# A change to a kernel

A Trainium2 kernel in raw Bass. Each change is traced through the code before it is run; then its result is given, and at the end why.

## The inputs

From the reference program:

~~~python
kernel_name = 'mk_seq_postln_d1_jaxref_r8_88e634'
~~~

The reference program's inputs, by name, type and shape:

~~~text
L0_attn_hidden_states: float32 [4, 512, 256]
L0_attn_Wq: float32 [256, 256]
L0_attn_Wk: float32 [256, 256]
L0_attn_Wv: float32 [256, 256]
L0_attn_Wb: float32 [256, 8]
L0_attn_conv_q: float32 [256, 4]
L0_attn_conv_k: float32 [256, 4]
L0_attn_conv_v: float32 [256, 4]
L0_attn_norm_w: float32 [32]
L0_attn_Wo: float32 [256, 256]
L0_ffn_Wr: float32 [256, 8]
L0_ffn_Wg: float32 [8, 256, 176]
L0_ffn_Wu: float32 [8, 256, 176]
L0_ffn_Wd: float32 [8, 176, 256]
~~~

## The kernel

This version passes the check below. Parts that the changes do not touch are left out, as marked.

~~~python
from contextlib import ExitStack
import concourse.bass as bass
from concourse import mybir
F32 = mybir.dt.float32
F32R = mybir.dt.float32r
I32 = mybir.dt.int32
ALU = mybir.AluOpType
ACT = mybir.ActivationFunctionType
AX = mybir.AxisListType
P = 128
B, T, D = 4, 512, 256
H, DH, TAPS = 8, 32, 4
HG, HL = 2, 4
C = 32
NC = T // C
G = HG * NC
KT = D // P
TT = T // P
E, I, TOP = 8, 176, 2
F = E * I
FT = F // P
BANK = 512
L2_EPS, RMS_EPS, LN_EPS = 1e-6, 1e-5, 1e-5
MAGIC = float(0x5F3759DF)
HT_CHUNKS = [(0, 4), (4, 8), (8, FT)]
NHT = len(HT_CHUNKS)
STEPS = TT * E + 4
DVE_PREPARE, DVE_MIX, DVE_EXPERTS = 28, 117, 25
def wide(ap):
    return ap.bitcast(F32)
def blocks(ap):
    return ap.rearrange("p (g i) -> p g i", i=C)
def along(ap, n):
    return ap.unsqueeze(2).broadcast_to((ap.shape[0], ap.shape[1], n))
def build(nc, x, wq, wk, wv, wb, cq, ck, cv, norm_w, wo, wr, wg, wu, wd, out):
    ctx = ExitStack()
    FIRST, LAST = 0, B - 1
    def sb(name, shape, dt=F32):
        return ctx.enter_context(nc.sbuf_tensor(name, shape, dt))
    def sem(name):
        return ctx.enter_context(nc.semaphore(name))
    with ctx:
# ... lines 43 to 47 left out
        wd_hi, wd_lo = (sb(f"wd_{s}", [P, FT, D], F32R) for s in ("hi", "lo"))
        taps = sb("taps", [P, 3, HG, TAPS])
        norm_col = sb("norm_col", [P, 1])
        wr_raw = sb("wr_raw", [P, KT, E])
        wb_raw = sb("wb_raw", [P, KT, E])
        ident = sb("ident", [P, P])
        eye = sb("eye", [P, C])
        causal = sb("causal", [P, C])
        before = sb("before", [P, E, E])
        xT_hi, xT_lo = (sb(f"xT_{s}", [P, KT, T], F32R) for s in ("hi", "lo"))
        y = sb("y", [P, 3, HG * T])
        tok = sb("tok", [P, 3, G * C])
        big = sb("big", [P, 2 * G * C])
        bd1 = sb("bd1", [P, G, HL, C])
        bd2 = sb("bd2", [P, G, HL, C])
        zb = sb("zb", [P, G * C])
        R = sb("R", [P, G, 2 * C])
        A = sb("A", [P, C * C])
        X = sb("X", [P, C * C])
# ... lines 67 to 71 left out
        x2 = sb("x2", [P, TT, D])
        stats, mv = sb("stats", [P, TT, 6]), sb("mv", [P, TT, 2])
        x2T_hi, x2T_lo = (sb(f"x2T_{s}", [P, KT, T], F32R) for s in ("hi", "lo"))
        lg, pr = sb("lg", [P, TT, E]), sb("pr", [P, TT, E])
        rank, cw = sb("rank", [P, TT, E]), sb("cw", [P, TT, E])
        row = sb("row", [P, 4, TT])
        sg = sb("sg", [P, 2, I])
        h = sb("h", [P, F])
        hT_hi, hT_lo = (sb(f"hT_{s}", [P, 2, 4, P], F32R) for s in ("hi", "lo"))
# ... lines 81 to 87 left out
        kn, TTr, Mx, QeT = (tok[:, 0, :] for _ in range(4))
        qn, Qe = (tok[:, 1, :] for _ in range(2))
        knf, pt = (tok[:, 2, :] for _ in range(2))
        Mt, otok, of = (zb[:] for _ in range(3))
        Y = zb[:, 0:256]
        pair, tie = (zb[:, j * TT * E * E:(j + 1) * TT * E * E].rearrange("p (t e f) -> p t e f", t=TT, e=E) for j in range(2))
        rhs1 = big[:].rearrange("p (g n) -> p g n", n=2 * C)
        prod = big[:]
        Nst, PU = (big[:, j * G * C:(j + 1) * G * C].rearrange("p (g n) -> p g n", n=C) for j in range(2))
        on, sqo = big[:, 0:G * C], big[:, G * C:2 * G * C]
        x1 = big[:, 0:TT * D].rearrange("p (t n) -> p t n", t=TT)
        WU = R
        S = A[:].rearrange("p (r c n) -> p r c n", r=HG, c=NC)
        of_hi, of_lo = (w[:].rearrange("p k t -> p (k t)") for w in (xT_hi, xT_lo))
        yout = x2
        wb_wide = A[:, 0:KT * P].rearrange("p (k n) -> p k n", k=KT)
        def pieces():
            for e in range(E):
                yield gu_hi[:, :, e, :], gu_lo[:, :, e, :], (wg[e], wu[e]), KT
            for f in range(0, FT, 2):
                n = min(2, FT - f)
                yield wd_hi[:, f:f + n, :], wd_lo[:, f:f + n, :], wd.rearrange("e i n -> (e i) n")[f * P:(f + n) * P, :], n
        PIECES = list(pieces())
        slots = [h[:, k * KT * 2 * I:(k + 1) * KT * 2 * I] for k in range(2)]
        def slot(j):
            hi = PIECES[j][0]
            n = hi.shape[1] * hi.shape[2]
            return slots[j % 2][:, 0:n].rearrange("p (t n) -> p t n", t=hi.shape[1])
        def loaded(j):
            return 16 * sum(2 if i < E else 1 for i in range(j % 2, j + 1, 2))
        BETWEEN = [range(0, 2), range(2, 6), range(6, 10), range(10, 14)]
        def earlier(b, k):
            return not isinstance(b, int) or b >= k
        TRANSPOSE_AT = {4: (0, 0), 7: (0, 1), 1: (1, 2)}
        DOWN_AT = {5: (0, 0), 0: (1, 1), 2: (1, 2)}
        def due(table, n):
            t, e = divmod(n, E)
            if e in table and 0 <= t - table[e][0] < TT:
                return t - table[e][0], table[e][1]
            return None
        pa = ctx.enter_context(nc.psum_tensor("pa", [P, 4, BANK], F32))
        pg = [ctx.enter_context(nc.psum_tensor(f"pg{i}", [P, BANK], F32)) for i in range(2)]
        ph = ctx.enter_context(nc.psum_tensor("ph", [P, BANK], F32))
        py = ctx.enter_context(nc.psum_tensor("py", [P, BANK], F32))
        paf = pa[:].rearrange("p r n -> p (r n)")
        pa64 = paf.rearrange("p (g n) -> p g n", n=2 * C)
        names = """ld_x ld_res ld_small ld_w ld_slot0 ld_slot1 st_out
            const_ok split_ok stage_free zero_ok
            xT_ready xT_hi_done xT_lo_done proj_ready tap_done proj_free th_done silu_done tok_done
            sq_done rs_done norm_done bdKt_done knf_done rhs1_done bdK_done mm1_done pt_done A_done
            bdP_done inv_done mul_done TT_done bdT_done mm2_done wu_done mm4_done m_done n_done
            mm3_done qe_done pu_done mt_done bdM_done qet_done bdQe_done s_done rec_done o_ready
            otok_done sqo_done ro_done on_done of_done of_hi_done of_lo_done wo_ready x1_done pm_done down_done x2_done
            x2T_ready x2T_hi_done x2T_lo_done lg_ready lm_done exp_done cw_done
            gu_ready silu2_done h_done hT_ready hT_hi_done hT_lo_done y1_done out_ok
            dve_p dve_a dve_m pool_a""".split()
        s = {n: sem(n) for n in names}
        def steps(step, first, last):
            if step:
                for n in range(first, last):
                    step(n)
# ... lines 149 to 152 left out
            def load_x(b):
                if b is not FIRST:
                    sp.wait_ge(s["rs_done"], b)
                sp.dma_start(xin[:], x[bass.ds(b, 1), :, :].rearrange("o (t p) n -> p (o t) n", p=P)).then_inc(s["ld_x"], 16)
            def load_res(b):
                if b is not LAST:
                    sp.wait_ge(s["tok_done"], 3 * (b + 2))
                else:
                    sp.wait_ge(s["x1_done"], b)
                sp.dma_start(xres[:], x[bass.ds(b, 1), :, :].rearrange("o (t p) n -> p (o t) n", p=P)).then_inc(s["ld_res"], 16)
            def store(b):
                sp.wait_ge(s["out_ok"], (b + 1))
                sp.dma_start(out[bass.ds(b, 1), :, :].rearrange("o (t p) n -> p (o t) n", p=P), yout[:]).then_inc(s["st_out"], 16)
# ... lines 166 to 199 left out
        def _(pe):
            def three(dst, a_hi, a_lo, b_hi, b_lo, first, last):
                pe.matmul(dst, a_hi, b_hi, start=first, stop=False)
                pe.matmul(dst, a_hi, b_lo, start=False, stop=False)
                return pe.matmul(dst, a_lo, b_hi, start=False, stop=last)
            def x_transposes(b):
                pe.wait_ge(s["ld_x"], 16 * (b + 1))
                if b is not FIRST:
                    pe.wait_ge(s["proj_free"], 7 * b)
                if earlier(b, 2):
                    pe.wait_ge(s["cw_done"], b - 1)
                for k in range(KT):
                    for t in range(TT):
                        last = pe.transpose(pa[:, k, t * P:(t + 1) * P], xin[:, t, k * P:(k + 1) * P], ident[:])
                    last.then_inc(s["xT_ready"], 1)
# ... lines 215 to 228 left out
            def gram(b):
                if b is not LAST:
                    pe.wait_ge(s["proj_free"], 7 * (b + 2))
                else:
                    pe.wait_ge(s["cw_done"], b)
                pe.wait_ge(s["rhs1_done"], b + 1)
                pe.wait_ge(s["bdK_done"], b + 1)
                for g in range(G):
                    last = pe.matmul(pa64[:, g, :], bd1[:, g, :, :].rearrange("p h i -> p (h i)"), rhs1[:, g, :], start=True, stop=True)
                last.then_inc(s["mm1_done"], 1)
            def solve(b):
                pe.wait_ge(s["norm_done"], 4 * (b + 1))
                pe.wait_ge(s["A_done"], b + 1)
                pe.wait_ge(s["pt_done"], b + 1)
                pe.wait_ge(s["bdT_done"], b + 1)
                for r in range(4):
                    for g in range(8 * r, 8 * r + 8):
                        last = pe.matmul(pa64[:, g, :], bd1[:, g, :, :].rearrange("p h i -> p (h i)"), R[:, g, :], start=True, stop=True)
                    last.then_inc(s["mm2_done"], 1)
                pe.wait_ge(s["bdKt_done"], b + 1)
                for r in range(4):
                    pe.wait_ge(s["wu_done"], 4 * b + r + 1)
                    for g in range(8 * r, 8 * r + 8):
                        last = pe.matmul(pa64[:, g, :], bd2[:, g, :, :].rearrange("p h i -> p (h i)"), WU[:, g, :], start=True, stop=True)
                    last.then_inc(s["mm4_done"], 1)
                pe.wait_ge(s["bdP_done"], b + 1)
                for r in range(4):
                    pe.wait_ge(s["m_done"], 4 * b + r + 1)
                    pe.wait_ge(s["n_done"], 4 * b + r + 1)
                    for g in range(8 * r, 8 * r + 8):
                        last = pe.matmul(pa64[:, g, :], bd2[:, g, :, :].rearrange("p h i -> p (h i)"), WU[:, g, :], start=True, stop=True)
                    last.then_inc(s["mm3_done"], 1)
            def recurrence(b, step):
                pe.wait_ge(s["qe_done"], 4 * (b + 1))
                pe.wait_ge(s["pu_done"], 4 * (b + 1))
                pe.wait_ge(s["bdM_done"], b + 1)
                for c in range(1, NC - 1):
                    pe.wait_ge(s["s_done"], (NC - 1) * b + c)
                    for hg in range(HG):
                        at = (c % 2) * HG * C + hg * C
                        last = pe.matmul(pa[:, 0, at:at + C], bd1[:, hg * NC + c, :, :].rearrange("p h i -> p (h i)"), S[:, hg, c, :], start=True, stop=True)
                    last.then_inc(s["rec_done"], 1)
                    step(c)
            def outputs(b):
                pe.wait_ge(s["bdQe_done"], b + 1)
                pe.wait_ge(s["s_done"], (NC - 1) * (b + 1))
                for hg in range(HG):
                    for c in range(NC):
                        last = pe.matmul(pa[:, 2 + hg, c * C:(c + 1) * C], bd2[:, hg * NC + c, :, :].rearrange("p h i -> p (h i)"), S[:, hg, c, :], start=True, stop=True)
                    last.then_inc(s["o_ready"], 1)
            def out_projection(b):
                pe.wait_ge(s["otok_done"], HG * (b + 1))
                pe.wait_ge(s["of_lo_done"], b + 1)
                for t in range(TT):
                    for hg in range(HG):
                        at = hg * T + t * P
                        last = three(pa[:, t, 0:D], of_hi[:, at:at + P], of_lo[:, at:at + P], wo_hi[:, hg, :], wo_lo[:, hg, :], hg == 0, hg == HG - 1)
                    last.then_inc(s["wo_ready"], 1)
            def router(b):
                pe.wait_ge(s["x2_done"], b + 1)
                for k in range(KT):
                    for t in range(TT):
                        last = pe.transpose(pa[:, k, t * P:(t + 1) * P], x2[:, t, k * P:(k + 1) * P], ident[:])
                    last.then_inc(s["x2T_ready"], 1)
                pe.wait_ge(s["x2T_lo_done"], KT * (b + 1))
                for t in range(TT):
                    for k in range(KT):
                        a, c = (w[:, k, t * P:(t + 1) * P] for w in (x2T_hi, x2T_lo))
                        last = three(pa[:, 2, t * E:(t + 1) * E], a, c, wr_hi[:, k, :], wr_lo[:, k, :], k == 0, k == KT - 1)
                last.then_inc(s["lg_ready"], 1)
            def transposes(m, t, j):
                f0, f1 = HT_CHUNKS[j]
                if t or j:
                    pe.wait_ge(s["hT_lo_done"], NHT * (TT * m + t) + j)
                pe.wait_ge(s["h_done"], TT * E * m + t * E + (f1 * P - 1) // I + 1)
                for f in range(f0, f1):
                    last = pe.transpose(ph[:, (f - f0) * P:(f - f0 + 1) * P], h[:, f * P:(f + 1) * P], ident[:])
                last.then_inc(s["hT_ready"], 1)
            def down(m, t, j):
                if j == 0 and t:
                    pe.wait_ge(s["y1_done"], TT * m + t)
                pe.wait_ge(s["hT_lo_done"], NHT * (TT * m + t) + j + 1)
                at = (NHT * t + j) % 2
                f0, f1 = HT_CHUNKS[j]
                for f in range(f0, f1):
                    last = three(py[:, 0:D], hT_hi[:, at, f - f0, :], hT_lo[:, at, f - f0, :], wd_hi[:, f, :], wd_lo[:, f, :], f == 0, f == FT - 1)
                last.then_inc(s["down_done"], 1)
# ... lines 316 to 328 left out
            def body(b, prepares, step):
                if prepares:
                    x_transposes(b + 1)
                    projections(b + 1)
                steps(step, 0, 2)
                gram(b)
                steps(step, 2, 18)
                solve(b)
                recurrence(b, lambda c: steps(step, 17 + c, 18 + c) if c < 11 else None)
                outputs(b)
                steps(step, 28, STEPS)
                out_projection(b)
                router(b)
# ... lines 342 to 353 left out
        def _(act):
            def spread(dst, src, done):
                for q in range(HL):
                    rows = slice(q * C, q * C + C)
                    last = act.activation(dst[rows, :, q, :], blocks(src[rows]), ACT.Copy)
                last.then_inc(done, 1)
            def x_split(b):
                if earlier(b, 2):
                    act.wait_ge(s["wo_ready"], TT * (b - 1))
                for k in range(KT):
                    act.wait_ge(s["xT_ready"], KT * b + k + 1)
                    act.activation(xT_hi[:, k, :], pa[:, k, :], ACT.Copy).then_inc(s["xT_hi_done"], 1)
            def taps_and_silu(b):
                act.wait_ge(s["proj_free"], 7 * b + 1)
                act.activation(blocks_of_beta(th), btr.rearrange("p (c r) -> p r c", r=C)[:, 0:HG, :], ACT.Tanh, scale=0.5).then_inc(s["th_done"], 1)
                for j in range(3):
                    for hg in range(HG):
                        n = HG * j + hg
                        act.wait_ge(s["proj_ready"], 7 * b + n + 2)
                        act.activation(y[:, j, hg * T:(hg + 1) * T], pa[:, (n + 3) % 4, :], ACT.Copy,
                                       scale=taps[:, j, hg, TAPS - 1:TAPS]).then_inc(s["tap_done"], 1)
                    if j:
                        silu(b, j - 1)
                silu(b, 2)
            def squares(b):
                for j in range(2):
                    act.wait_ge(s["tok_done"], 3 * b + j + 1)
                    act.activation(sq[:, j * 1024:(j + 1) * 1024], tok[:, j, :], ACT.Square).then_inc(s["sq_done"], 1)
            def silu(b, j):
                act.wait_ge(s["proj_free"], 7 * b + 1 + HG * (j + 1))
                act.activation(y[:, j, :], y[:, j, :], ACT.Silu).then_inc(s["silu_done"], 1)
            def spread_k(b):
                act.wait_ge(s["knf_done"], b + 1)
                spread(bd1, knf, s["bdK_done"])
            def spread_k_tokens(b):
                act.wait_ge(s["norm_done"], 4 * b + 1)
                spread(bd2, kn, s["bdKt_done"])
            def take_p(b):
                act.wait_ge(s["A_done"], b + 1)
                act.activation(blocks(pt), pa64[:, :, C:2 * C], ACT.Copy).then_inc(s["pt_done"], 1)
            def take_solved(b):
                act.wait_ge(s["TT_done"], b + 1)
                spread(bd1, TTr, s["bdT_done"])
                for r in range(4):
                    act.wait_ge(s["mm2_done"], 4 * b + r + 1)
                    act.activation(WU[:, 8 * r:8 * r + 8, :], pa64[:, 8 * r:8 * r + 8, :], ACT.Copy).then_inc(s["wu_done"], 1)
                for r in range(4):
                    act.wait_ge(s["m_done"], 4 * b + r + 1)
                    act.activation(Nst[:, 8 * r:8 * r + 8, :], pa64[:, 8 * r:8 * r + 8, C:2 * C], ACT.Copy).then_inc(s["n_done"], 1)
                act.wait_ge(s["mm4_done"], 4 * (b + 1))
                act.wait_ge(s["pm_done"], b + 1)
                spread(bd2, pt, s["bdP_done"])
                act.wait_ge(s["mt_done"], b + 1)
                spread(bd1, Mt, s["bdM_done"])
                for r in range(4):
                    act.wait_ge(s["qe_done"], 4 * b + r + 1)
                    act.activation(PU[:, 8 * r:8 * r + 8, :], pa64[:, 8 * r:8 * r + 8, C:2 * C], ACT.Copy).then_inc(s["pu_done"], 1)
                act.wait_ge(s["qet_done"], b + 1)
                spread(bd2, QeT, s["bdQe_done"])
            def normalise_o(b):
                act.wait_ge(s["otok_done"], HG * (b + 1))
                act.activation(sqo, otok, ACT.Square).then_inc(s["sqo_done"], 1)
            def take_of(b):
                act.wait_ge(s["of_done"], b + 1)
                act.activation(of_hi, of, ACT.Copy).then_inc(s["of_hi_done"], 1)
            def x2_split(b):
                if b is not FIRST:
                    act.wait_ge(s["gu_ready"], TT * E * b)
                for k in range(KT):
                    act.wait_ge(s["x2T_ready"], KT * b + k + 1)
                    act.activation(x2T_hi[:, k, :], pa[:, k, :], ACT.Copy).then_inc(s["x2T_hi_done"], 1)
                act.wait_ge(s["lm_done"], b + 1)
                act.activation(pr[:], lg[:], ACT.Exp).then_inc(s["exp_done"], 1)
# ... lines 427 to 441 left out
            def blocks_of_beta(ap):
                return ap[:].rearrange("p (r c) -> p r c", r=HG)
            act.wait_ge(s["zero_ok"], 1)
            def high_parts(part):
                for j in BETWEEN[part]:
                    act.wait_ge(s[f"ld_slot{j % 2}"], loaded(j))
                    act.activation(PIECES[j][0], slot(j), ACT.Copy).then_inc(s["mul_done"], 1)
            def body(b, prepares, step):
                if prepares:
                    x_split(b + 1)
                spread_k(b)
                if prepares:
                    taps_and_silu(b + 1)
                spread_k_tokens(b)
                steps(step, 0, 2)
                take_p(b)
                steps(step, 2, 18)
                if step is None:
                    high_parts(1)
                    high_parts(2)
                take_solved(b)
                steps(step, 18, 28)
                if prepares:
                    squares(b + 1)
                if step is None:
                    high_parts(3)
                normalise_o(b)
                steps(step, 28, STEPS)
                take_of(b)
                x2_split(b)
# ... lines 472 to 482 left out
        def _(pool):
            def normalise(b):
                k_rs, q_rs = rs[:, 0:G], rs[:, G:2 * G]
                pool.wait_ge(s["rs_done"], b + 1)
                pool.tensor_tensor(blocks(kn), blocks(tok[:, 0, :]), along(k_rs, C), ALU.mult).then_inc(s["norm_done"], 1)
                pool.wait_ge(s["norm_done"], 4 * b + 1)
                pool.tensor_tensor(R[:, :, 0:C], blocks(kn), along(nbeta[:], C), ALU.mult).then_inc(s["norm_done"], 1)
                pool.tensor_tensor(blocks(qn), blocks(tok[:, 1, :]), along(q_rs, C), ALU.mult).then_inc(s["norm_done"], 1)
                pool.wait_ge(s["tok_done"], 3 * (b + 1))
                pool.tensor_tensor(R[:, :, C:2 * C], blocks(tok[:, 2, :]), along(beta[:], C), ALU.mult).then_inc(s["norm_done"], 1)
            def mask_p(b):
                pool.wait_ge(s["pt_done"], b + 1)
                pool.tensor_tensor(blocks(pt), blocks(pt), causal[:].unsqueeze(1).broadcast_to((P, G, C)), ALU.mult).then_inc(s["pm_done"], 1)
            def normalise_o(b):
                pool.wait_ge(s["ro_done"], b + 1)
                pool.tensor_tensor(blocks(on), blocks(otok), along(ro[:], C), ALU.mult).then_inc(s["on_done"], 1)
                pool.wait_ge(s["of_hi_done"], b + 1)
                pool.tensor_tensor(of_lo, of, wide(of_hi), ALU.subtract).then_inc(s["of_lo_done"], 1)
            own = [0]
            def settled(ins):
                own[0] += 1
                ins.then_inc(s["pool_a"], 1)
                pool.wait_ge(s["pool_a"], own[0])
# ... lines 506 to 511 left out
            settled(pool.memset(before[:], 1.0))
            pool.affine_select(out=before[:], in_=before[:], compare_op=ALU.is_gt, fill=0.0, base=0, pattern=[[1, E], [-1, E]], channel_multiplier=0).then_inc(s["const_ok"], 1)
            def low_parts(part):
                for j in BETWEEN[part]:
                    pool.wait_ge(s["mul_done"], j + 1)
                    pool.tensor_tensor(PIECES[j][1], slot(j), wide(PIECES[j][0]), ALU.subtract).then_inc(s["stage_free"], 1)
            def body(b, prepares, first=False):
                mask_p(b)
                if first:
                    low_parts(1)
                    low_parts(2)
                    low_parts(3)
                normalise_o(b)
                if prepares:
                    normalise(b + 1)
# ... lines 527 to 533 left out
        def _(dve):
            class Own:
                def __init__(self, semaphore, per_batch):
                    self.sem, self.per, self.n, self.b = semaphore, per_batch, 0, 0
                def begin(self, b, n=0):
                    self.b, self.n = b, n
                def __call__(self, ins):
                    self.n += 1
                    ins.then_inc(self.sem, 1)
                    return self.n
                def wait(self, k=None):
                    dve.wait_ge(self.sem, self.per * self.b + (self.n if k is None else k))
# ... lines 546 to 560 left out
            def moments(o, st, m, var):
                o(dve.tensor_tensor(m[:, :, 0], st[:, :, 1], st[:, :, 4], ALU.add))
                o(dve.tensor_tensor(m[:, :, 1], st[:, :, 1], st[:, :, 4], ALU.subtract))
                o(dve.tensor_tensor(var, st[:, :, 2], st[:, :, 5], ALU.add))
                o.wait()
                o(dve.tensor_scalar(var, var, 1.0 / D, LN_EPS, ALU.mult, ALU.add))
                o(dve.scalar_tensor_tensor(m[:, :, 1], m[:, :, 1], 0.25, m[:, :, 1], ALU.mult, ALU.mult))
                o(dve.tensor_scalar(m[:, :, 0], m[:, :, 0], 0.5, None, ALU.mult))
                o.wait()
                o(dve.tensor_tensor(var, var, m[:, :, 1], ALU.add))
                o.wait()
            def x_split(b):
                own_p.begin(b)
                for k in range(KT):
                    dve.wait_ge(s["xT_hi_done"], KT * b + k + 1)
                    dve.tensor_tensor(xT_lo[:, k, :], pa[:, k, :], wide(xT_hi[:, k, :]), ALU.subtract).then_inc(s["xT_lo_done"], 1)
            def convolve(b):
                dve.wait_ge(s["proj_ready"], 7 * b + 1)
                dve.transpose(btr, pa[:, 2, :]).then_inc(s["proj_free"], 1)
                for j in range(3):
                    last = [0, 0]
                    for shift in range(1, TAPS):
                        for hg in range(HG):
                            n = HG * j + hg
                            if shift == 1:
                                dve.wait_ge(s["tap_done"], 6 * b + n + 1)
                            else:
                                own_p.wait(last[hg])
                            at = y[:, j, hg * T + shift:(hg + 1) * T]
                            ins = dve.scalar_tensor_tensor(at, pa[:, (n + 3) % 4, 0:T - shift], taps[:, j, hg, TAPS - 1 - shift:TAPS - shift], at, ALU.mult, ALU.add)
                            if shift == TAPS - 1:
                                ins.then_inc(s["proj_free"], 1)
                            else:
                                last[hg] = own_p(ins)
                    if j == 0:
                        dve.wait_ge(s["th_done"], b + 1)
                        own_p(dve.tensor_scalar(beta[:], th[:], 0.5, 0.5, ALU.mult, ALU.add))
                        own_p(dve.tensor_scalar(nbeta[:], th[:], -0.5, -0.5, ALU.mult, ALU.add))
            def norms(b):
                if earlier(b, 1):
                    dve.wait_ge(s["bdQe_done"], b)
                for j in range(3):
                    to_tokens(b, j)
                for j in range(2):
                    dve.wait_ge(s["sq_done"], 2 * b + j + 1)
                    k = own_p(dve.tensor_reduce(ss[:, j * G:(j + 1) * G], blocks(sq[:, j * 1024:(j + 1) * 1024]), AX.X, ALU.add))
                own_p.wait()
                own_p(dve.tensor_scalar(ss[:], ss[:], L2_EPS, None, ALU.add))
                own_p.wait()
                rsqrt(own_p, ss[:], ri[:], rt[:], rs[:])
                dve.tensor_scalar(rs[:, G:2 * G], rs[:, G:2 * G], float(DH) ** -0.5, None, ALU.mult).then_inc(s["rs_done"], 1)
                assert own_p.n == DVE_PREPARE, own_p.n
            def to_tokens(b, j):
                dve.wait_ge(s["silu_done"], 3 * b + j + 1)
                dve.transpose(tok[:, j, :], y[:, j, :]).then_inc(s["tok_done"], 1)
            def k_to_channels(b):
                own.begin(b)
                dve.wait_ge(s["norm_done"], 4 * (b + 1))
                dve.transpose(knf, kn).then_inc(s["knf_done"], 1)
            def to_channels(b):
                own(dve.transpose(rhs1[:, :, 0:C], R[:, :, 0:C]))
                dve.transpose(rhs1[:, :, C:2 * C], blocks(qn)).then_inc(s["rhs1_done"], 1)
            A3, X3 = (m[:].rearrange("p (i j) -> p i j", j=C) for m in (A, X))
            def cube(at, rows, size):
                return prod[:, at:at + rows * size * size].rearrange("p (i c j) -> p i c j", c=size, j=size)
            def Y3(k, size):
                return Y[:, k * size * size:(k + 1) * size * size].rearrange("p (i j) -> p i j", j=size)
            def invert(b, step):
# ... lines 629 to 655 left out
                                own(dve.tensor_reduce(o3, cube(k * each, rows, size), AX.X, ALU.add))
                    size *= 2
                own.wait()
                dve.wait_ge(s["bdKt_done"], b + 1)
                dve.transpose(blocks(TTr).rearrange("p g i -> p i g"), X3[:]).then_inc(s["TT_done"], 1)
            def take_m(b):
                for r in range(4):
                    dve.wait_ge(s["mm4_done"], 4 * b + r + 1)
                    gs = slice(8 * r, 8 * r + 8)
                    dve.tensor_tensor(blocks(Mx)[:, gs, :], pa64[:, gs, 0:C], eye[:].unsqueeze(1).broadcast_to((P, 8, C)), ALU.add).then_inc(s["m_done"], 1)
                dve.wait_ge(s["m_done"], 4 * (b + 1))
                dve.transpose(Mt, Mx).then_inc(s["mt_done"], 1)
            def recurrence(b, step):
                for r in range(4):
                    dve.wait_ge(s["mm3_done"], 4 * b + r + 1)
                    gs = slice(8 * r, 8 * r + 8)
                    dve.tensor_tensor(blocks(Qe)[:, gs, :], pa64[:, gs, 0:C], blocks(qn)[:, gs, :], ALU.add).then_inc(s["qe_done"], 1)
                dve.wait_ge(s["qe_done"], 4 * (b + 1))
                dve.transpose(QeT, Qe).then_inc(s["qet_done"], 1)
                N4 = Nst.rearrange("p (r c) n -> p r c n", r=HG)
                own(dve.memset(S[:, :, 0, :], 0.0))
                dve.wait_ge(s["n_done"], 4 * (b + 1))
                own.wait()
                dve.tensor_copy(S[:, :, 1, :], N4[:, :, 0, :]).then_inc(s["s_done"], 1)
                for c in range(1, NC - 1):
                    dve.wait_ge(s["rec_done"], (NC - 2) * b + c)
                    at = (c % 2) * HG * C
                    dve.tensor_tensor(S[:, :, c + 1, :], pa[:, 0, at:at + HG * C].rearrange("p (r n) -> p r n", r=HG), N4[:, :, c, :], ALU.add).then_inc(s["s_done"], 1)
                    step(c)
            def take_output(b):
                for hg in range(HG):
                    dve.wait_ge(s["o_ready"], HG * b + hg + 1)
                    dve.wait_ge(s["pu_done"], 4 * (b + 1))
                    gs = slice(hg * NC, (hg + 1) * NC)
                    dve.tensor_tensor(blocks(otok)[:, gs, :], pa[:, 2 + hg, :].rearrange("p (c n) -> p c n", n=C), PU[:, gs, :], ALU.add).then_inc(s["otok_done"], 1)
            def normalise_o(b):
                dve.wait_ge(s["sqo_done"], b + 1)
                own(dve.tensor_reduce(so[:, 0:G], blocks(sqo), AX.X, ALU.add))
                own.wait()
                own(dve.tensor_scalar(so[:, 0:G], so[:, 0:G], 1.0 / DH, RMS_EPS, ALU.mult, ALU.add))
                own.wait()
                rsqrt(own, so[:, 0:G], io[:, 0:G], to[:, 0:G], ro[:, 0:G])
                dve.tensor_copy(to[:, 0:1], so[:, 0:1]).then_inc(s["ro_done"], 1)
            def o_to_channels(b):
                dve.wait_ge(s["on_done"], b + 1)
                dve.transpose(of, on).then_inc(s["of_done"], 1)
# ... lines 702 to 773 left out
                    dve.tensor_tensor(hT_lo[:, k % 2, 0:f1 - f0, :], ph[:, 0:(f1 - f0) * P].rearrange("p (f n) -> p f n", n=P), wide(hT_hi[:, k % 2, 0:f1 - f0, :]), ALU.subtract).then_inc(s["hT_lo_done"], 1)
# ... lines 775 to 818 left out
            def body(b, prepares, step):
                k_to_channels(b)
                if prepares:
                    x_split(b + 1)
                to_channels(b)
                if prepares:
                    convolve(b + 1)
                steps(step, 0, 2)
                place = iter(range(2, 18))
                def within_inversion():
                    n = next(place, None)
                    if step and n is not None:
                        step(n)
                invert(b, within_inversion)
                for n in place:
                    steps(step, n, n + 1)
                take_m(b)
                recurrence(b, lambda c: steps(step, 17 + c, 18 + c) if c < 11 else None)
                if prepares:
                    norms(b + 1)
                take_output(b)
                normalise_o(b)
                steps(step, 28, STEPS)
                o_to_channels(b)
                if step is None:
                    dve.wait_ge(s["stage_free"], len(PIECES))
                    dve.tensor_copy(rs2[:, 0:1], va2[:, 0:1]).then_inc(s["split_ok"], 1)
                layer_norm(b)
                route(b)
# ... lines 848 to 858 left out
NAMES = ["hidden_states", "Wq", "Wk", "Wv", "Wb", "conv_q", "conv_k", "conv_v", "norm_w", "Wo"]
_INS = [f"L0_attn_{n}" for n in NAMES] + [f"L0_ffn_{n}" for n in ("Wr", "Wg", "Wu", "Wd")]
def kernel(**inputs):
    import numpy as np
    import concourse.bacc as bacc
    from concourse.bass_utils import run_bass_kernel_spmd
    nc = bacc.Bacc("TRN2", target_bir_lowering=False, num_devices=1)
    arrays, args = {}, []
    for name in _INS:
        a = np.ascontiguousarray(inputs[name])
        arrays[f"in_{name}"] = a
        args.append(nc.dram_tensor(f"in_{name}", a.shape, mybir.dt.from_np(a.dtype), kind="ExternalInput").ap())
    args.append(nc.dram_tensor("out_x", (B, T, D), F32, kind="ExternalOutput").ap())
# ... lines 872 to 874 left out
~~~

## The check

Each version is built for the chip and then run in the instruction-level simulator with its race detector on. The run must end, and the outputs must be finite and agree with the reference within bounds. A version can fail by a data race, a semaphore race, a deadlock, NaN or inf, wrong values, a read of memory that it has not written, or a refusal by the build. The simulator fills memory that was never written with NaN and refuses most reads of bytes that still belong to an earlier tile. The race detector takes semaphore waits and drains, with what follows from them, as order. Queue order serves between TensorE's matmuls and transposes, except in the row-tile case below; on another engine it does not order a compute instruction's write after an earlier compute instruction's read, whatever the distance. It also counts as data races, when nothing orders them, two engines on one PSUM bank and 32-partition quadrant, reads included; two matmuls from different row tiles of one tiling mode into one bank and quadrant; and two Pool instructions in which different Q7 cores both read or both write the same 16 partitions, the cores being counted from each operand's start partition. A wait on an engine's compute instruction covers its earlier compute instructions. Most reads of SBUF or PSUM bytes last written under another tensor's name are refused, padding included.

## Change 1, to the kernel above

~~~diff
--- before.py
+++ after.py
@@ -3,6 +3,7 @@
 from concourse import mybir
 F32 = mybir.dt.float32
 F32R = mybir.dt.float32r
+F16 = mybir.dt.float16
 I32 = mybir.dt.int32
 ALU = mybir.AluOpType
 ACT = mybir.ActivationFunctionType
@@ -25,7 +26,7 @@
 HT_CHUNKS = [(0, 4), (4, 8), (8, FT)]
 NHT = len(HT_CHUNKS)
 STEPS = TT * E + 4
-DVE_PREPARE, DVE_MIX, DVE_EXPERTS = 28, 117, 25
+DVE_PREPARE, DVE_MIX, DVE_EXPERTS = 28, 147, 25
 def wide(ap):
     return ap.bitcast(F32)
 def blocks(ap):
@@ -48,8 +49,6 @@
         wd_hi, wd_lo = (sb(f"wd_{s}", [P, FT, D], F32R) for s in ("hi", "lo"))
         taps = sb("taps", [P, 3, HG, TAPS])
         norm_col = sb("norm_col", [P, 1])
-        wr_raw = sb("wr_raw", [P, KT, E])
-        wb_raw = sb("wb_raw", [P, KT, E])
         ident = sb("ident", [P, P])
         eye = sb("eye", [P, C])
         causal = sb("causal", [P, C])
@@ -58,8 +57,9 @@
         y = sb("y", [P, 3, HG * T])
         tok = sb("tok", [P, 3, G * C])
         big = sb("big", [P, 2 * G * C])
-        bd1 = sb("bd1", [P, G, HL, C])
-        bd2 = sb("bd2", [P, G, HL, C])
+        bd1, bd2 = (sb(f"bd{j}", [P, 2, G, HL, C], F16) for j in (1, 2))
+        halves = [sb(f"halves{j}", [P, 2, G * C], F16) for j in range(2)]
+        R_h = sb("R_h", [P, 2, G, 2 * C], F16)
         zb = sb("zb", [P, G * C])
         R = sb("R", [P, G, 2 * C])
         A = sb("A", [P, C * C])
@@ -72,9 +72,7 @@
         x2 = sb("x2", [P, TT, D])
         stats, mv = sb("stats", [P, TT, 6]), sb("mv", [P, TT, 2])
         x2T_hi, x2T_lo = (sb(f"x2T_{s}", [P, KT, T], F32R) for s in ("hi", "lo"))
-        lg, pr = sb("lg", [P, TT, E]), sb("pr", [P, TT, E])
-        rank, cw = sb("rank", [P, TT, E]), sb("cw", [P, TT, E])
-        row = sb("row", [P, 4, TT])
+        cw = sb("cw", [P, TT, E])
         sg = sb("sg", [P, 2, I])
         h = sb("h", [P, F])
         hT_hi, hT_lo = (sb(f"hT_{s}", [P, 2, 4, P], F32R) for s in ("hi", "lo"))
@@ -93,11 +91,16 @@
         pair, tie = (zb[:, j * TT * E * E:(j + 1) * TT * E * E].rearrange("p (t e f) -> p t e f", t=TT, e=E) for j in range(2))
         rhs1 = big[:].rearrange("p (g n) -> p g n", n=2 * C)
         prod = big[:]
+        wr_raw, wb_raw = (zb[:, j * KT * E:(j + 1) * KT * E].rearrange("p (k e) -> p k e", e=E) for j in range(2))
+        S_new = zb[:, 0:HG * C].rearrange("p (r n) -> p r n", r=HG)
+        lg, pr, rank = (zb[:, 2 * TT * E * E + j * TT * E:2 * TT * E * E + (j + 1) * TT * E].rearrange("p (t e) -> p t e", e=E) for j in range(3))
+        row = zb[:, 2 * TT * E * E + 3 * TT * E:2 * TT * E * E + 3 * TT * E + 4 * TT].rearrange("p (j t) -> p j t", t=TT)
         Nst, PU = (big[:, j * G * C:(j + 1) * G * C].rearrange("p (g n) -> p g n", n=C) for j in range(2))
         on, sqo = big[:, 0:G * C], big[:, G * C:2 * G * C]
         x1 = big[:, 0:TT * D].rearrange("p (t n) -> p t n", t=TT)
-        WU = R
-        S = A[:].rearrange("p (r c n) -> p r c n", r=HG, c=NC)
+        WU_h = R[:].rearrange("p g n -> p (g n)").bitcast(F16).rearrange("p (s g n) -> p s g n", s=2, n=2 * C)
+        rhs_h = [a.bitcast(F16).rearrange("p (g n) -> p g n", n=2 * C) for a in (A[:], zb[:])]
+        S_h = A[:].bitcast(F16).rearrange("p (s r c n) -> p s r c n", s=2, r=HG, c=NC)
         of_hi, of_lo = (w[:].rearrange("p k t -> p (k t)") for w in (xT_hi, xT_lo))
         yout = x2
         wb_wide = A[:, 0:KT * P].rearrange("p (k n) -> p k n", k=KT)
@@ -135,6 +138,9 @@
             const_ok split_ok stage_free zero_ok
             xT_ready xT_hi_done xT_lo_done proj_ready tap_done proj_free th_done silu_done tok_done
             sq_done rs_done norm_done bdKt_done knf_done rhs1_done bdK_done mm1_done pt_done A_done
+            rhs_hi rhs_lo R_hi R_lo wl_done
+            K_hi K_lo bdK_low Kt_hi Kt_lo bdKt_low T_hi T_lo bdT_low P_hi P_lo bdP_low
+            M_hi M_lo bdM_low Q_hi Q_lo bdQe_low
             bdP_done inv_done mul_done TT_done bdT_done mm2_done wu_done mm4_done m_done n_done
             mm3_done qe_done pu_done mt_done bdM_done qet_done bdQe_done s_done rec_done o_ready
             otok_done sqo_done ro_done on_done of_done of_hi_done of_lo_done wo_ready x1_done pm_done down_done x2_done
@@ -202,6 +208,11 @@
                 pe.matmul(dst, a_hi, b_hi, start=first, stop=False)
                 pe.matmul(dst, a_hi, b_lo, start=False, stop=False)
                 return pe.matmul(dst, a_lo, b_hi, start=False, stop=last)
+            def three16(dst, bd, g, high, low):
+                b_hi, b_lo = (bd[:, part, g, :, :].rearrange("p h i -> p (h i)") for part in range(2))
+                pe.matmul(dst, b_hi, high, start=True, stop=False)
+                pe.matmul(dst, b_hi, low, start=False, stop=False)
+                return pe.matmul(dst, b_lo, high, start=False, stop=True)
             def x_transposes(b):
                 pe.wait_ge(s["ld_x"], 16 * (b + 1))
                 if b is not FIRST:
@@ -231,50 +242,56 @@
                     pe.wait_ge(s["proj_free"], 7 * (b + 2))
                 else:
                     pe.wait_ge(s["cw_done"], b)
-                pe.wait_ge(s["rhs1_done"], b + 1)
+                pe.wait_ge(s["rhs_lo"], b + 1)
                 pe.wait_ge(s["bdK_done"], b + 1)
+                pe.wait_ge(s["bdK_low"], b + 1)
                 for g in range(G):
-                    last = pe.matmul(pa64[:, g, :], bd1[:, g, :, :].rearrange("p h i -> p (h i)"), rhs1[:, g, :], start=True, stop=True)
+                    last = three16(pa64[:, g, :], bd1, g, rhs_h[0][:, g, :], rhs_h[1][:, g, :])
                 last.then_inc(s["mm1_done"], 1)
             def solve(b):
-                pe.wait_ge(s["norm_done"], 4 * (b + 1))
+                pe.wait_ge(s["R_lo"], b + 1)
                 pe.wait_ge(s["A_done"], b + 1)
                 pe.wait_ge(s["pt_done"], b + 1)
                 pe.wait_ge(s["bdT_done"], b + 1)
+                pe.wait_ge(s["bdT_low"], b + 1)
                 for r in range(4):
                     for g in range(8 * r, 8 * r + 8):
-                        last = pe.matmul(pa64[:, g, :], bd1[:, g, :, :].rearrange("p h i -> p (h i)"), R[:, g, :], start=True, stop=True)
+                        last = three16(pa64[:, g, :], bd1, g, R_h[:, 0, g, :], R_h[:, 1, g, :])
                     last.then_inc(s["mm2_done"], 1)
                 pe.wait_ge(s["bdKt_done"], b + 1)
+                pe.wait_ge(s["bdKt_low"], b + 1)
                 for r in range(4):
-                    pe.wait_ge(s["wu_done"], 4 * b + r + 1)
+                    pe.wait_ge(s["wl_done"], 4 * b + r + 1)
                     for g in range(8 * r, 8 * r + 8):
-                        last = pe.matmul(pa64[:, g, :], bd2[:, g, :, :].rearrange("p h i -> p (h i)"), WU[:, g, :], start=True, stop=True)
+                        last = three16(pa64[:, g, :], bd2, g, WU_h[:, 0, g, :], WU_h[:, 1, g, :])
                     last.then_inc(s["mm4_done"], 1)
                 pe.wait_ge(s["bdP_done"], b + 1)
+                pe.wait_ge(s["bdP_low"], b + 1)
                 for r in range(4):
                     pe.wait_ge(s["m_done"], 4 * b + r + 1)
                     pe.wait_ge(s["n_done"], 4 * b + r + 1)
                     for g in range(8 * r, 8 * r + 8):
-                        last = pe.matmul(pa64[:, g, :], bd2[:, g, :, :].rearrange("p h i -> p (h i)"), WU[:, g, :], start=True, stop=True)
+                        last = three16(pa64[:, g, :], bd2, g, WU_h[:, 0, g, :], WU_h[:, 1, g, :])
                     last.then_inc(s["mm3_done"], 1)
             def recurrence(b, step):
                 pe.wait_ge(s["qe_done"], 4 * (b + 1))
                 pe.wait_ge(s["pu_done"], 4 * (b + 1))
                 pe.wait_ge(s["bdM_done"], b + 1)
+                pe.wait_ge(s["bdM_low"], b + 1)
                 for c in range(1, NC - 1):
                     pe.wait_ge(s["s_done"], (NC - 1) * b + c)
                     for hg in range(HG):
                         at = (c % 2) * HG * C + hg * C
-                        last = pe.matmul(pa[:, 0, at:at + C], bd1[:, hg * NC + c, :, :].rearrange("p h i -> p (h i)"), S[:, hg, c, :], start=True, stop=True)
+                        last = three16(pa[:, 0, at:at + C], bd1, hg * NC + c, S_h[:, 0, hg, c, :], S_h[:, 1, hg, c, :])
                     last.then_inc(s["rec_done"], 1)
                     step(c)
             def outputs(b):
                 pe.wait_ge(s["bdQe_done"], b + 1)
+                pe.wait_ge(s["bdQe_low"], b + 1)
                 pe.wait_ge(s["s_done"], (NC - 1) * (b + 1))
                 for hg in range(HG):
                     for c in range(NC):
-                        last = pe.matmul(pa[:, 2 + hg, c * C:(c + 1) * C], bd2[:, hg * NC + c, :, :].rearrange("p h i -> p (h i)"), S[:, hg, c, :], start=True, stop=True)
+                        last = three16(pa[:, 2 + hg, c * C:(c + 1) * C], bd2, hg * NC + c, S_h[:, 0, hg, c, :], S_h[:, 1, hg, c, :])
                     last.then_inc(s["o_ready"], 1)
             def out_projection(b):
                 pe.wait_ge(s["otok_done"], HG * (b + 1))
@@ -355,8 +372,11 @@
             def spread(dst, src, done):
                 for q in range(HL):
                     rows = slice(q * C, q * C + C)
-                    last = act.activation(dst[rows, :, q, :], blocks(src[rows]), ACT.Copy)
+                    last = act.activation(dst[rows, 0, :, q, :], blocks(src[rows, 0, :]), ACT.Copy)
                 last.then_inc(done, 1)
+            def high(b, src, k, done):
+                act.activation(halves[k][:, 0, :], src, ACT.Copy).then_inc(done, 1)
+                act.wait_ge(done, b + 1)
             def x_split(b):
                 if earlier(b, 2):
                     act.wait_ge(s["wo_ready"], TT * (b - 1))
@@ -384,32 +404,41 @@
                 act.activation(y[:, j, :], y[:, j, :], ACT.Silu).then_inc(s["silu_done"], 1)
             def spread_k(b):
                 act.wait_ge(s["knf_done"], b + 1)
-                spread(bd1, knf, s["bdK_done"])
+                high(b, knf, 0, s["K_hi"])
+                spread(bd1, halves[0], s["bdK_done"])
+                act.wait_ge(s["rhs1_done"], b + 1)
+                act.activation(rhs_h[0], rhs1, ACT.Copy).then_inc(s["rhs_hi"], 1)
             def spread_k_tokens(b):
-                act.wait_ge(s["norm_done"], 4 * b + 1)
-                spread(bd2, kn, s["bdKt_done"])
+                high(b, kn, 1, s["Kt_hi"])
+                spread(bd2, halves[1], s["bdKt_done"])
+                act.activation(R_h[:, 0, :, :], R[:], ACT.Copy).then_inc(s["R_hi"], 1)
             def take_p(b):
                 act.wait_ge(s["A_done"], b + 1)
                 act.activation(blocks(pt), pa64[:, :, C:2 * C], ACT.Copy).then_inc(s["pt_done"], 1)
+                act.wait_ge(s["bdKt_low"], b + 1)
+                act.wait_ge(s["pm_done"], b + 1)
+                high(b, pt, 1, s["P_hi"])
             def take_solved(b):
                 act.wait_ge(s["TT_done"], b + 1)
-                spread(bd1, TTr, s["bdT_done"])
+                high(b, TTr, 0, s["T_hi"])
+                spread(bd1, halves[0], s["bdT_done"])
                 for r in range(4):
                     act.wait_ge(s["mm2_done"], 4 * b + r + 1)
-                    act.activation(WU[:, 8 * r:8 * r + 8, :], pa64[:, 8 * r:8 * r + 8, :], ACT.Copy).then_inc(s["wu_done"], 1)
+                    act.activation(WU_h[:, 0, 8 * r:8 * r + 8, :], pa64[:, 8 * r:8 * r + 8, :], ACT.Copy).then_inc(s["wu_done"], 1)
                 for r in range(4):
                     act.wait_ge(s["m_done"], 4 * b + r + 1)
                     act.activation(Nst[:, 8 * r:8 * r + 8, :], pa64[:, 8 * r:8 * r + 8, C:2 * C], ACT.Copy).then_inc(s["n_done"], 1)
                 act.wait_ge(s["mm4_done"], 4 * (b + 1))
-                act.wait_ge(s["pm_done"], b + 1)
-                spread(bd2, pt, s["bdP_done"])
+                spread(bd2, halves[1], s["bdP_done"])
                 act.wait_ge(s["mt_done"], b + 1)
-                spread(bd1, Mt, s["bdM_done"])
+                high(b, Mt, 0, s["M_hi"])
+                spread(bd1, halves[0], s["bdM_done"])
                 for r in range(4):
                     act.wait_ge(s["qe_done"], 4 * b + r + 1)
                     act.activation(PU[:, 8 * r:8 * r + 8, :], pa64[:, 8 * r:8 * r + 8, C:2 * C], ACT.Copy).then_inc(s["pu_done"], 1)
                 act.wait_ge(s["qet_done"], b + 1)
-                spread(bd2, QeT, s["bdQe_done"])
+                high(b, QeT, 1, s["Q_hi"])
+                spread(bd2, halves[1], s["bdQe_done"])
             def normalise_o(b):
                 act.wait_ge(s["otok_done"], HG * (b + 1))
                 act.activation(sqo, otok, ACT.Square).then_inc(s["sqo_done"], 1)
@@ -490,9 +519,24 @@
                 pool.tensor_tensor(blocks(qn), blocks(tok[:, 1, :]), along(q_rs, C), ALU.mult).then_inc(s["norm_done"], 1)
                 pool.wait_ge(s["tok_done"], 3 * (b + 1))
                 pool.tensor_tensor(R[:, :, C:2 * C], blocks(tok[:, 2, :]), along(beta[:], C), ALU.mult).then_inc(s["norm_done"], 1)
+            def low(b, src, k, before, done):
+                pool.wait_ge(before, b + 1)
+                pool.tensor_tensor(halves[k][:, 1, :], src, halves[k][:, 0, :], ALU.subtract).then_inc(done, 1)
+            def low_starts(b):
+                low(b, knf, 0, s["K_hi"], s["K_lo"])
+                pool.wait_ge(s["rhs_hi"], b + 1)
+                pool.tensor_tensor(rhs_h[1], rhs1, rhs_h[0], ALU.subtract).then_inc(s["rhs_lo"], 1)
+                low(b, kn, 1, s["Kt_hi"], s["Kt_lo"])
+                pool.wait_ge(s["R_hi"], b + 1)
+                pool.tensor_tensor(R_h[:, 1, :, :], R[:], R_h[:, 0, :, :], ALU.subtract).then_inc(s["R_lo"], 1)
             def mask_p(b):
                 pool.wait_ge(s["pt_done"], b + 1)
                 pool.tensor_tensor(blocks(pt), blocks(pt), causal[:].unsqueeze(1).broadcast_to((P, G, C)), ALU.mult).then_inc(s["pm_done"], 1)
+                low(b, pt, 1, s["P_hi"], s["P_lo"])
+            def low_later(b):
+                low(b, TTr, 0, s["T_hi"], s["T_lo"])
+                low(b, Mt, 0, s["M_hi"], s["M_lo"])
+                low(b, QeT, 1, s["Q_hi"], s["Q_lo"])
             def normalise_o(b):
                 pool.wait_ge(s["ro_done"], b + 1)
                 pool.tensor_tensor(blocks(on), blocks(otok), along(ro[:], C), ALU.mult).then_inc(s["on_done"], 1)
@@ -516,10 +560,13 @@
                     pool.wait_ge(s["mul_done"], j + 1)
                     pool.tensor_tensor(PIECES[j][1], slot(j), wide(PIECES[j][0]), ALU.subtract).then_inc(s["stage_free"], 1)
             def body(b, prepares, first=False):
+                low_starts(b)
                 mask_p(b)
                 if first:
                     low_parts(1)
                     low_parts(2)
+                low_later(b)
+                if first:
                     low_parts(3)
                 normalise_o(b)
                 if prepares:
@@ -569,6 +616,12 @@
                 o.wait()
                 o(dve.tensor_tensor(var, var, m[:, :, 1], ALU.add))
                 o.wait()
+            def spread_low(b, dst, k, before, done):
+                dve.wait_ge(before, b + 1)
+                for q in range(HL):
+                    rows = slice(q * C, q * C + C)
+                    last = dve.tensor_copy(dst[rows, 1, :, q, :], blocks(halves[k][rows, 1, :]))
+                last.then_inc(done, 1)
             def x_split(b):
                 own_p.begin(b)
                 for k in range(KT):
@@ -598,7 +651,7 @@
                         own_p(dve.tensor_scalar(nbeta[:], th[:], -0.5, -0.5, ALU.mult, ALU.add))
             def norms(b):
                 if earlier(b, 1):
-                    dve.wait_ge(s["bdQe_done"], b)
+                    dve.wait_ge(s["Q_lo"], b)
                 for j in range(3):
                     to_tokens(b, j)
                 for j in range(2):
@@ -656,13 +709,19 @@
                                 own(dve.tensor_reduce(o3, cube(k * each, rows, size), AX.X, ALU.add))
                     size *= 2
                 own.wait()
-                dve.wait_ge(s["bdKt_done"], b + 1)
+                dve.wait_ge(s["R_lo"], b + 1)
                 dve.transpose(blocks(TTr).rearrange("p g i -> p i g"), X3[:]).then_inc(s["TT_done"], 1)
             def take_m(b):
+                spread_low(b, bd1, 0, s["T_lo"], s["bdT_low"])
+                for r in range(4):
+                    dve.wait_ge(s["wu_done"], 4 * b + r + 1)
+                    gs = slice(8 * r, 8 * r + 8)
+                    dve.tensor_tensor(WU_h[:, 1, gs, :], pa64[:, gs, :], WU_h[:, 0, gs, :], ALU.subtract).then_inc(s["wl_done"], 1)
                 for r in range(4):
                     dve.wait_ge(s["mm4_done"], 4 * b + r + 1)
                     gs = slice(8 * r, 8 * r + 8)
                     dve.tensor_tensor(blocks(Mx)[:, gs, :], pa64[:, gs, 0:C], eye[:].unsqueeze(1).broadcast_to((P, 8, C)), ALU.add).then_inc(s["m_done"], 1)
+                spread_low(b, bd2, 1, s["P_lo"], s["bdP_low"])
                 dve.wait_ge(s["m_done"], 4 * (b + 1))
                 dve.transpose(Mt, Mx).then_inc(s["mt_done"], 1)
             def recurrence(b, step):
@@ -672,15 +731,23 @@
                     dve.tensor_tensor(blocks(Qe)[:, gs, :], pa64[:, gs, 0:C], blocks(qn)[:, gs, :], ALU.add).then_inc(s["qe_done"], 1)
                 dve.wait_ge(s["qe_done"], 4 * (b + 1))
                 dve.transpose(QeT, Qe).then_inc(s["qet_done"], 1)
+                spread_low(b, bd1, 0, s["M_lo"], s["bdM_low"])
                 N4 = Nst.rearrange("p (r c) n -> p r c n", r=HG)
-                own(dve.memset(S[:, :, 0, :], 0.0))
+                own(dve.memset(S_h[:, :, :, 0, :], 0.0))
                 dve.wait_ge(s["n_done"], 4 * (b + 1))
                 own.wait()
-                dve.tensor_copy(S[:, :, 1, :], N4[:, :, 0, :]).then_inc(s["s_done"], 1)
-                for c in range(1, NC - 1):
-                    dve.wait_ge(s["rec_done"], (NC - 2) * b + c)
-                    at = (c % 2) * HG * C
-                    dve.tensor_tensor(S[:, :, c + 1, :], pa[:, 0, at:at + HG * C].rearrange("p (r n) -> p r n", r=HG), N4[:, :, c, :], ALU.add).then_inc(s["s_done"], 1)
+                for c in range(NC - 1):
+                    if c == 0:
+                        own(dve.tensor_copy(S_new[:], N4[:, :, 0, :]))
+                        own(dve.tensor_copy(S_h[:, 0, :, 1, :], N4[:, :, 0, :]))
+                    else:
+                        dve.wait_ge(s["rec_done"], (NC - 2) * b + c)
+                        at = (c % 2) * HG * C
+                        product = pa[:, 0, at:at + HG * C].rearrange("p (r n) -> p r n", r=HG)
+                        own(dve.tensor_tensor(S_h[:, 0, :, c + 1, :], product, N4[:, :, c, :], ALU.add))
+                        own(dve.tensor_tensor(S_new[:], product, N4[:, :, c, :], ALU.add))
+                    own.wait()
+                    dve.tensor_tensor(S_h[:, 1, :, c + 1, :], S_new[:], S_h[:, 0, :, c + 1, :], ALU.subtract).then_inc(s["s_done"], 1)
                     step(c)
             def take_output(b):
                 for hg in range(HG):
@@ -821,8 +888,10 @@
                 if prepares:
                     x_split(b + 1)
                 to_channels(b)
+                spread_low(b, bd1, 0, s["K_lo"], s["bdK_low"])
                 if prepares:
                     convolve(b + 1)
+                spread_low(b, bd2, 1, s["Kt_lo"], s["bdKt_low"])
                 steps(step, 0, 2)
                 place = iter(range(2, 18))
                 def within_inversion():
@@ -834,6 +903,7 @@
                     steps(step, n, n + 1)
                 take_m(b)
                 recurrence(b, lambda c: steps(step, 17 + c, 18 + c) if c < 11 else None)
+                spread_low(b, bd2, 1, s["Q_lo"], s["bdQe_low"])
                 if prepares:
                     norms(b + 1)
                 take_output(b)
@@ -862,7 +932,7 @@
     import numpy as np
     import concourse.bacc as bacc
     from concourse.bass_utils import run_bass_kernel_spmd
-    nc = bacc.Bacc("TRN2", target_bir_lowering=False, num_devices=1)
+    nc = bacc.Bacc("TRN2", target_bir_lowering=False, num_devices=1, dynamic_dma_scratch_size=1024)
     arrays, args = {}, []
     for name in _INS:
         a = np.ascontiguousarray(inputs[name])
~~~

### Trace

1. Hunks in diff order.
- F16 is named; DVE_MIX goes from 117 to 147.
- wr_raw, wb_raw, lg, pr, rank and row become views of zb.
- bd1/bd2 become [P,2,G,HL,C] fp16; halves0, halves1 and R_h are new.
- WU_h lies over R, rhs_h over A and zb, S_h over A, S_new over zb[:,0:64].
- New semaphores cover the high and low parts.
- PE: three16 replaces single fp32 matmuls in gram, solve, recurrence and outputs.
- ACT: `high` precedes each spread; it also writes rhs_h[0], R_h[:,0] and WU_h[:,0].
- Pool: `low` jobs are added, with low_starts, low_later and one in mask_p.
- DVE: spread_low is added, the WU_h low part in take_m, the TT wait becomes R_lo, the norms wait becomes Q_lo, and the recurrence loop is rewritten.
- The DMA scratch shrinks to 1024.

2. Shapes. A and zb hold 1024 fp32, which is 2048 fp16: rhs_h is 32*64 = 2048, S_h is 2*2*16*32 = 2048. R holds 2048 fp32, so WU_h = 2*32*64 = 4096 fp16. The route views end at 512+96+16 = 624, inside 1024. bd1 is 2*4096*2 = 16 KiB, as before. halves and R_h add 16 KiB; the scratch gives back about 15 KiB and the removed tensors under 1 KiB. The whole total cannot be formed from the printed lines.

3. Operand legality. Matmuls take fp16 on both sides into fp32 PSUM. Pool touches only SBUF in `low`. The DVE subtraction into WU_h has one PSUM input. spread_low reads and writes the same 32-row quadrant. Nothing illegal is found.

4. PSUM groups. three16 opens each g with start=True and closes it before the next g. The Trainium skill's PSUM page says first_mm clears bits, not data, so finished neighbours in the bank survive.

5. halves[0], part 0. K is read by the ACT spread (`bdK_done`) and by Pool (`K_lo`). The T write waits `TT_done`, which follows mm1_done, for which PE waited `bdK_done`, `rhs_lo` and `bdK_low`. The M write waits `mt_done`, after DVE waited `T_lo`; the ACT spread of T reaches ACT again through `mm2_done`. Ordered.

6. halves[1]. Is the P write ordered after ACT's own spread of Kt? `bdKt_low` alone does not show it, since Pool's Kt low part starts from Kt_hi. But pt_done comes from a later ACT instruction, Pool waits for it, and ACT waits `pm_done` before `high(b, pt, 1, ...)`. That covers the spread. For Q, bdP_done goes through mm3 to qe_done and back to ACT.

7. zb and R. rhs_h[1] is read by gram, and Y is written only after the product. S_new is written after `spread_low(b, bd1, 0, s["M_lo"], ...)`, so Mt has been read by ACT and Pool. S_new's rewrite at c waits `rec_done`, which follows s_done of the previous trip. WU_h overwrites R after mm2, by which time R_lo has been reached. DVE reads bank r only after wu_done r, and PE rewrites it after `wl_done`.

8. Deadlock on the first batch? ACT runs high_parts(1) and (2) before take_solved, and Pool runs low_parts(1) and (2) before low_later. Part 3 comes after on both. The orders match.

9. Counts. The original `own` calls in the recurrence were the memset; the new loop adds two for each of 15 trips, so 117+30 = 147. s_done still rises by 15 per batch: c=0 gives 1, c=14 gives 15.

10. The loop's last line. The old loop was `for c in range(1, NC - 1):` with `step(c)` in it. The new one is `for c in range(NC - 1):`, and `step(c)` stays at loop level. Does c=0 now call something? The callback is `lambda c: steps(step, 17 + c, 18 + c) if c < 11 else None`, so c=0 runs expert step 17. Before that, `place = iter(range(2, 18))` and `for n in place: steps(step, n, n + 1)` have already issued 2 to 17. So DVE issues step 17 twice in every batch that has a step. The first batch has step None, so nothing is repeated there. PE still starts at c=1 with step 18, and ACT runs 2..17 and then 18..27.

11. What does the second step 17 touch? n=17 is t=2, e=1. TRANSPOSE_AT[1] = (1, 2), so due gives token tile 1, chunk 2. The DVE step body is partly left out, but its hT_lo write is printed: `dve.tensor_tensor(hT_lo[:, k % 2, 0:f1 - f0, :], ph[...], ...).then_inc(s["hT_lo_done"], 1)`. If it follows that table, k = 3*1+2 = 5 and the repeat rewrites hT_lo[:,1].

12. PE meanwhile. At c=1 PE waits s_done for 1, which DVE raises before step(0). PE then runs step 18: t=2, e=2, DOWN_AT[2] = (1, 2), so down(m,1,2) reads hT_lo[:,1] with at = 5 % 2 = 1. Its gate is `hT_lo_done` >= 12m+6, met by the first step 17. No wait separates this read from the repeated write, which comes after s_done 1. A write and a read of the same SBUF bytes are unordered.

13. Do the pg banks collide there too? PE's step 19 at c=2 waits s_done 2, raised after the repeat, so that reuse is covered. But any h_done or hT_lo_done increment in the repeat leaves those counts one ahead. From step 28 on, where no s_done paces PE, waits such as `h_done` in transposes would pass one instruction early, so PE could read h before the last expert is written. Later batches carry the surplus.

14. Could an assertion stop the build first? DVE_EXPERTS is 25 per batch, too few for 32 expert steps to count individually, so step 17 probably adds nothing to it. The step body is unseen; this stays a small chance. Deadlock is unlikely, since the counts only run ahead.

15. Weighing. The aliasing and the fp16 splitting hold up. The repeated step 17 is certain from the printed lines, and its clearest effect is DVE rewriting hT_lo[:,1] while PE's down reads it, with early counts afterwards. The race detector should report it before any value comparison. The forecast is a data race, with a build assertion or wrong values as lesser alternatives.

Verdict before the run: it fails with a data race (chance of passing: 8 in 100).

### Result

The version failed with a data race.

~~~text
RaceCondition: Single-core race (core 0)
READ(hT_lo) without proper synchronization with prior op WRITE(hT_lo) which is DVE instruction #477, but this READ is only synchronized with DVE instructions through #475.
Prior Instruction I-5848 : DVE TensorTensor wait:S[hT_hi_done]>=R[DVE_tmp_5751] out=[dt.float32r@hT_lo_set+512:[[1024, 128], [1, 384]]] in=[dt.float32@ph_set:[[512, 128], [1, 384]], dt.float32@hT_hi_set+512:[[1024, 128], [1, 384]]] op=AluOpType.subtract  update:S[hT_lo_done]++1
Current Instruction I-1720 :  PE Matmult out=[dt.float32@py_set:[[512, 128], [1, 256]]] in=[dt.float32r@wd_hi_set+2048:[[2816, 128], [1, 256]], dt.float32r@hT_lo_set+512:[[1024, 128], [1, 128]]] start_tensor_calc=False stop_tensor_calc=False tile_size=(128, 128) tile_position=(0, 0) 
~~~

## Trying a fix

Steps 10 to 12 found it. The prior write, DVE #477, covers `hT_lo` from 512 over 384 columns, chunk 2; the current PE read takes `hT_lo` at 512 with `wd_hi` at 2048, f=8. `step(c)` must skip c=0, where PE has no counterpart.

~~~diff
--- before.py
+++ after.py
@@ -749,5 +749,6 @@
                     own.wait()
                     dve.tensor_tensor(S_h[:, 1, :, c + 1, :], S_new[:], S_h[:, 0, :, c + 1, :], ALU.subtract).then_inc(s["s_done"], 1)
-                    step(c)
+                    if c:
+                        step(c)
             def take_output(b):
                 for hg in range(HG):
~~~

With c=0 skipped, DVE issues step 17 once and resumes at 18 for c=1, as PE does, so the repeated `hT_lo` write and the surplus counts vanish. The recurrence still makes 15 `s_done` increments and 31 `own` calls, so 147 stands. No space or wait is added. The remaining risk is a second fault among the shared views, or fp16 accuracy, which the early stop hid; the printed waits appear to order the views. Chance of passing: 85 in 100.

The patched version passed the check.

The pass confirms that skipping c=0 closes the race in the check; it was not run on a chip. It shows neither which left-out DVE lines the repeated step ran nor what its surplus increment would have done. The guard cures the fault: it removes the repeated call, adds no order, and gives up no part of the change. PE's recurrence already starts at c=1, so no other printed place needs mending.

## Why change 1 failed

The rule is the check's: a read and a write of the same SBUF bytes on two engines need a wait, or what follows from one, between them. Before the change `for c in range(1, NC - 1):` never handed 0 to the callback, so each expert step was issued once and the `hT_lo_done` gate stood for its only write.

A chip could be harmed (not run). The repeat may store equal bytes, but its extra `hT_lo_done` increment stays. At step 29 `down` waits for 12m+10, which nine true writes plus the extra satisfy, so the tenth chunk can be read before it is written.

The trace in hindsight. Step 10 decided it, and steps 11 and 12 carried it to the tile and the gate. Recounted: 117+30=147, 15 increments of s_done, k=5, 624 columns, 16 KiB added for `halves` and `R_h`.

Step 11 assumed that the left-out DVE body follows `TRANSPOSE_AT`; the message's offset and width fit, though tile 3 has the same offsets. Step 10's None step in the first batch, and step 14's reading of DVE_EXPERTS, rested on left-out lines; the result shows that no build assertion came first. The early `hT_lo_done` count of step 13 is a real second effect, not run alone (its `h_done` example rests on left-out lines). That version's pass also settles, for the check, the space and aliasing left open in step 2 and traced in step 7.

To carry over. When a loop that calls a pipelined callback gains a first trip, run the callback with the new index and compare it with the steps already issued. A repeated step leaves an extra semaphore increment behind as well as a repeated write.
